# A change to a kernel

A Trainium2 kernel in Tile. Each change is traced through the code before it is run; then its result is given, and at the end why.

## The inputs

From the reference program:

~~~python
kernel_name = 'mk_seq_preln_d2_jaxref_r8_639f72'
~~~

The reference program's inputs, by name, type and shape:

~~~text
L0_attn_x: float32 [16, 512, 128]
L0_attn_W_in: float32 [512, 128]
L0_attn_conv_w: float32 [256, 1, 4]
L0_attn_conv_b: float32 [256]
L0_attn_A_log: float32 [256, 16]
L0_attn_D: float32 [256]
L0_attn_W_out: float32 [128, 256]
L0_ffn_Wp: float32 [128, 128]
L0_ffn_bp: float32 [128]
L0_ffn_We: float32 [8, 128, 128]
L0_ffn_be: float32 [8, 128]
L0_ffn_Vg: float32 [8, 128, 64]
L1_attn_W_DQ: float32 [128, 32]
L1_attn_W_UQ: float32 [32, 128]
L1_attn_W_QR: float32 [32, 64]
L1_attn_W_DKV: float32 [128, 32]
L1_attn_W_UK: float32 [32, 128]
L1_attn_W_UV: float32 [32, 128]
L1_attn_W_KR: float32 [128, 4]
L1_attn_W_O: float32 [128, 128]
L1_ffn_w1_w: float32 [512, 128]
L1_ffn_w1_s: float32 [512]
L1_ffn_w2_w: float32 [512, 128]
L1_ffn_w2_s: float32 [512]
L1_ffn_h1_w: float32 [512, 512]
L1_ffn_h1_s: float32 [512]
L1_ffn_h2_w: float32 [512, 512]
L1_ffn_h2_s: float32 [512]
L1_ffn_w3_w: float32 [128, 512]
L1_ffn_w3_s: float32 [128]
~~~

## The kernel

This version passes the check below. Parts that the changes do not touch are left out, as marked.

~~~python
import math
from contextlib import ExitStack
import concourse.bass as bass
import concourse.tile as tile
from concourse import mybir, bass_isa
from concourse.masks import make_identity
from concourse._compat import with_exitstack
F32 = mybir.dt.float32
F32R = mybir.dt.float32r
AF = mybir.ActivationFunctionType
ALU = mybir.AluOpType
AX = mybir.AxisListType
PSUM = bass.MemoryType.PSUM
P = 128
NB = 16
S = 512
NT = S // P
DM = 128
# ... lines 19 to 28 stand in the diff
        getattr(inst, "ins", inst), getattr(prev, "ins", prev).name,
        mybir.DependencyInfo(mybir.DependencyClass.NoSync, mybir.DependencyReason.DATA),
        reason="table order",
    )
@with_exitstack
def kernel_body(
    ctx: ExitStack,
    tc: tile.TileContext,
    x: bass.AP,
    w_in: bass.AP,
    conv_row: bass.AP,
    ssm_vec: bass.AP,
    w_out: bass.AP,
    vgt: bass.AP,
    wexp: bass.AP,
    bexp: bass.AP,
    w_lat: bass.AP,
    w_q: bass.AP,
    w_k: bass.AP,
    sel: bass.AP,
    w_uv: bass.AP,
    w_o: bass.AP,
    tab_k: bass.AP,
    tab_q: bass.AP,
    w12: bass.AP,
    h1: bass.AP,
    h2: bass.AP,
    w3: bass.AP,
    ffn_vec: bass.AP,
    out: bass.AP,
):
    nc = tc.nc
    xr = x.rearrange("(b t p) d -> b p t d", p=P, t=NT)
    outr = out.rearrange("(b t p) d -> b p t d", p=P, t=NT)
# ... lines 63 to 102 stand in the diff
        for t in range(NT):
            nc.vector.bn_stats(st[:, t, :], xt[:, t, :])
        for t in range(NT):
            nc.vector.bn_aggr(mv[:, t, :], st[:, t, :])
        ve = ln.tile([P, NT], F32, tag="ve", name=f"ve_{name}")
        nc.vector.tensor_scalar_add(ve, mv[:, :, 1], EPS)
        rstd = ln.tile([P, NT], F32, tag="rstd", name=f"rstd_{name}")
        nc.gpsimd.tensor_tensor(rstd, ve, mhalf, ALU.pow)
        xn = ln.tile([P, NT, DM], F32, tag="xn", name=f"xn_{name}")
        for t in range(NT):
            nc.vector.tensor_scalar(
                xn[:, t, :], xt[:, t, :], mv[:, t, 0:1], rstd[:, t : t + 1],
                ALU.subtract, ALU.mult,
            )
        ps = psum.tile([P, S], F32, tag="msc", name=f"lnT_{name}")
        for t in range(NT):
            nc.tensor.transpose(ps[:, t * P : (t + 1) * P], xn[:, t, :], ident)
        return ps
    rw = []
    wn = []
# ... lines 123 to 329 stand in the diff
        shape = list(src.shape)
        parts = [ffnw.tile(shape, F32R, tag=f"{name}{i}", name=f"{name}{i}") for i in range(2)]
        flat = [p.rearrange("p k c -> p (k c)") if len(shape) == 3 else p for p in parts]
        sf = src.rearrange("p k c -> p (k c)") if len(shape) == 3 else src
        for c in range(0, sf.shape[1], S):
            st = stage.tile([P, S], F32, tag="wst", name=f"{name}st{c}")
            nc.sync.dma_start(out=st, in_=sf[:, c : c + S])
            nc.gpsimd.tensor_copy(flat[0][:, c : c + S], st)
            nc.gpsimd.tensor_sub(flat[1][:, c : c + S], st, flat[0][:, c : c + S].bitcast(F32))
        return parts
    wst = ctx.enter_context(tc.tile_pool(name="wst", bufs=1))
    w12p = load_parts(w12, "w12", wst)
    h1p = load_parts(h1, "h1", wst)
    h2p = load_parts(h2, "h2", wst)
    w3p = load_parts(w3, "w3", wst)
    with ExitStack() as sc:
        work = sc.enter_context(tc.tile_pool(name="workC", bufs=2))
        esb = sc.enter_context(tc.tile_pool(name="esb", bufs=3))
        psum = sc.enter_context(tc.tile_pool(name="psC", bufs=1, space=PSUM))
        cmask2 = work.tile([P, 2, P], F32, tag="cmask2", name="cmask2", bufs=1)
        nc.gpsimd.memset(cmask2, 1.0)
        nc.gpsimd.affine_select(
            out=cmask2, in_=cmask2, pattern=[[0, 2], [1, P]], compare_op=ALU.is_ge,
            fill=0.0, base=0, channel_multiplier=-1,
        )
        vts = []
        for i in range(2):
            v = work.tile([P, NT, NH, 32], F32, tag=f"v{i}", name=f"v{i}", bufs=1)
            nc.gpsimd.memset(v, 0.0)
            nc.gpsimd.memset(v[:, :, :, DH : DH + 1], 1.0)
            vts.append(v)
        def project(b, got):
            ps = layernorm_t(xs[b], psum, f"c{b}")
            xT = work.tile([P, S], F32, tag="xT", name=f"xT{b}")
            nc.scalar.copy(xT, ps)
            yield
            pl = psum.tile([96, S], F32, tag="msc", name=f"pl{b}")
            nc.tensor.matmul(pl, wlat_sb, xT, start=True, stop=True)
            cc = work.tile([96, S], F32, tag="cc", name=f"cc{b}")
            nc.vector.tensor_mul(cc, pl, tabk_sb)
            yield
            pq = psum.tile([P, S], F32, tag="msc", name=f"pq{b}")
            nc.tensor.matmul(pq, wq_sb[64:96, 0:P], cc[64:96, :], start=True, stop=True)
            qr = work.tile([P, S], F32, tag="qr", name=f"qr{b}")
            nc.vector.tensor_mul(qr, pq, tabq_sb)
            yield
            v = vts[b % 2]
            pv = psum.tile([P, NT, NH, DH], F32, tag="msc", name=f"pv{b}")
            for t in range(NT):
                nc.tensor.matmul(
                    pv[:, t, :, :], cc[0:32, t * P : (t + 1) * P], wuv_sb,
                    start=True, stop=True,
                )
            nc.scalar.copy(
                v.rearrange("p t h d -> p (t h) d")[:, :, 0:DH],
                pv.rearrange("p t h d -> p (t h) d"),
            )
            yield
            qT = work.tile([P, 4, S], F32, tag="qT", name=f"qT{b}")
            kT = work.tile([P, 4, S], F32, tag="kT", name=f"kT{b}")
            got.extend([qT, kT, v])
            for g in range(4):
                pq = psum.tile([P, S], F32, tag="msc", name=f"pqg{b}_{g}")
                nc.tensor.matmul(
                    pq, wq_sb[64:96, (1 + g) * P : (2 + g) * P], cc[64:96, :],
                    start=True, stop=False,
                )
                nc.tensor.matmul(
                    pq, sel_sb[:, g * P : (g + 1) * P], qr, start=False, stop=True
                )
                nc.scalar.copy(qT[:, g, :], pq)
                yield
                pk = psum.tile([P, S], F32, tag="msc", name=f"pkg{b}_{g}")
                nc.tensor.matmul(
                    pk, wk_sb[:, g * P : (g + 1) * P], cc[0:40, :], start=True, stop=True
                )
                nc.vector.tensor_copy(kT[:, g, :], pk)
                yield
        OFF = [0, 512, 1024, 896]
        NCOL = 1280
        def scores(b, got, heads):
            qT, kT, _ = got
            pss = [
                psum.tile([P, 3 * S], F32, tag="sc", name=f"sc{b}_{h}", bufs=2) for h in heads
            ]
            for j in range(NT):
                for h, ps in zip(heads, pss):
                    g, r = h // 4, 32 * (h % 4)
                    nc.tensor.matmul(
                        ps[:, OFF[j] : OFF[j] + S - j * P],
                        kT[r : r + 32, g, j * P : (j + 1) * P],
                        qT[r : r + 32, g, j * P :],
                        start=True, stop=True, tile_position=(r, 0),
                    )
            es = []
            for h, ps in zip(heads, pss):
                e = esb.tile([P, NCOL], F32, tag="e", name=f"e{b}_{h}")
                nc.vector.tensor_scalar(e, ps[:, 0:NCOL], 80.0, -80.0, ALU.min, ALU.max)
                nc.scalar.activation(e, e, AF.Exp, scale=RSQ)
                for lo, step in ((0, S), (896, P)):
                    d = e[:, lo : lo + 2 * step].rearrange("p (a c) -> p a c", c=step)
                    nc.gpsimd.tensor_mul(d[:, :, 0:P], d[:, :, 0:P], cmask2)
                es.append(e)
            return es
        def values(av, got, heads, es):
            v = got[2]
            for j in range(NT):
                for h, e in zip(heads, es):
                    r = 32 * (h % 4)
                    nc.tensor.matmul(
                        av[r : r + 32, j * P :], v[:, j, h, :],
                        e[:, OFF[j] : OFF[j] + S - j * P],
                        start=(j == 0), stop=(j == NT - 1), tile_position=(0, r),
                    )
        def normalise(b, g, av, attn):
            oT = work.tile([P, S], F32, tag="oT", name=f"oT{b}_{g}")
            nc.scalar.copy(oT, av)
            pn = psum.tile([P, NT, 4, 32], F32, tag="msc", name=f"pn{b}_{g}")
            for t in range(NT):
                nc.tensor.transpose(pn[:, t, :, :], oT[:, t * P : (t + 1) * P], ident)
            rs = work.tile([P, NT, 4], F32, tag="rs", name=f"rs{b}_{g}")
            nc.vector.reciprocal(rs, pn[:, :, :, DH])
            nc.vector.tensor_mul(
                attn.rearrange("p t (h d) -> p t h d", d=DH)[:, :, 4 * g : 4 * g + 4, :],
                pn[:, :, :, 0:DH],
                rs.unsqueeze(3).to_broadcast([P, NT, 4, DH]),
            )
        def attend(b, got, nextp):
            attn = work.tile([P, NT, DM], F32, tag="attn", name=f"attn{b}")
            avs = {}
            last = None
            def finish(heads, es):
                g = heads[0] // 4
                if g not in avs:
                    avs[g] = psum.tile([P, S], F32, tag="av", name=f"av{b}_{g}")
                values(avs[g], got, heads, es)
                if heads[1] % 4 == 3:
                    normalise(b, g, avs[g], attn)
            for pr in range(NH // 2):
                heads = [2 * pr, 2 * pr + 1]
                es = scores(b, got, heads)
                if last is not None:
                    finish(*last)
                last = (heads, es)
                for _ in range(2):
                    next(nextp, None)
            finish(*last)
            for _ in nextp:
                pass
            pt = psum.tile([P, S], F32, tag="msc", name=f"pt{b}")
            for t in range(NT):
                nc.tensor.transpose(pt[:, t * P : (t + 1) * P], attn[:, t, :], ident)
            aT = work.tile([P, S], F32, tag="aT", name=f"aT{b}")
            nc.scalar.copy(aT, pt)
            po = psum.tile([P, NT, DM], F32, tag="msc", name=f"poc{b}")
            for t in range(NT):
                nc.tensor.matmul(
                    po[:, t, :], aT[:, t * P : (t + 1) * P], wo_sb, start=True, stop=True
                )
            nc.vector.tensor_add(xs[b], po, xs[b])
        got = []
        for _ in project(0, got):
            pass
        for b in range(NB):
            ngot = []
            nextp = project(b + 1, ngot) if b + 1 < NB else iter(())
            attend(b, got, nextp)
            got = ngot
    with ExitStack() as sd:
        work = sd.enter_context(tc.tile_pool(name="workD", bufs=2))
# ... lines 500 to 531 stand in the diff
                work.tile([P, 4, S], F32R, tag=f"hin{i}", name=f"hin{b}_{i}", bufs=3)
                for i in range(2)
# ... lines 534 to 551 stand in the diff
                work.tile([P, 4, S], F32R, tag=f"hin{i}", name=f"h{li}_{b}_{i}", bufs=3)
                for i in range(2)
# ... lines 554 to 573 stand in the diff
            for t in range(NT):
                nc.tensor.transpose(pt[:, t, :], oT[:, t * P : (t + 1) * P], ident)
            ot = work.tile([P, NT, DM], F32, tag="ot", name=f"ot{b}")
            nc.vector.tensor_add(ot, pt, xs[b])
            nc.sync.dma_start(out=outr[b], in_=ot)
        NPR = NB // 2
        xin, hin = {}, {}
        for b in (0, 1):
            xin[b] = stage_in(b)
        for b in (0, 1):
            hin[b] = stage_gate(b, xin[b])
        for p in range(NPR):
            bs = (2 * p, 2 * p + 1)
            nx = (2 * p + 2, 2 * p + 3) if p + 1 < NPR else ()
            for b in bs:
                hin[b] = stage_hid(b, 2, h1p, hin[b])
            for b in nx:
                xin[b] = stage_in(b)
            for b in bs:
                hin[b] = stage_hid(b, 3, h2p, hin[b])
            for b in nx:
                hin[b] = stage_gate(b, xin[b])
            for b in bs:
                stage_out(b, hin[b])
def _rope_tables():
    import numpy as np
    inv = (np.float32(10000.0) ** (-np.arange(0, 4, 2, dtype=np.float32) / np.float32(4))).astype(np.float32)
    ang = (np.arange(S, dtype=np.float32)[:, None] * inv).astype(np.float32).astype(np.float64)
    cos = np.repeat(np.cos(ang).T, 2, axis=0)
    sin = np.repeat(np.sin(ang).T, 2, axis=0)
    sin[0::2] = -sin[0::2]
    return cos.astype(np.float32), sin.astype(np.float32)
def _layout(i):
    import numpy as np
    f = np.float32
    swap = [1, 0, 3, 2]
    cos, sin = _rope_tables()
    a = {}
    a["x"] = i["L0_attn_x"].reshape(NB * S, DM)
    a["w_in"] = i["L0_attn_W_in"].T
    a["conv_row"] = i["L0_attn_conv_w"][:, 0, :].T.reshape(NK * 256)
    a["ssm_vec"] = np.concatenate(
        [
            i["L0_attn_conv_b"].reshape(2, P).T,
            i["L0_attn_D"].reshape(2, P).T,
            i["L0_attn_A_log"].reshape(2, P, NS).transpose(1, 0, 2).reshape(P, 2 * NS),
        ],
        axis=1,
    )
    a["w_out"] = i["L0_attn_W_out"].T.reshape(2, P, DM).transpose(1, 0, 2)
    a["vgt"] = i["L0_ffn_Vg"].transpose(2, 0, 1)
    a["wexp"] = np.concatenate(
        [i["L0_ffn_Wp"].T, i["L0_ffn_We"].transpose(2, 0, 1).reshape(DM, NE * DM)], axis=1
    )
    a["bexp"] = np.concatenate([i["L0_ffn_be"], i["L0_ffn_bp"][None]], axis=0)
    kr = i["L1_attn_W_KR"]
    lat = np.zeros((DM, 96), f)
    lat[:, 0:32] = i["L1_attn_W_DKV"]
# ... lines 632 to 634 left out
    a["w_lat"] = lat
# ... lines 636 to 644 left out
    sel = np.zeros((P, 4, 4, 32), f)
    for d in range(4):
        wk[32 + d, :, :, DH + d] = 1.0
        wk[36 + d, :, :, DH + d] = 1.0
        for h in range(NH):
            sel[4 * h + d, h // 4, h % 4, DH + d] = 1.0
            sel[64 + 4 * h + d, h // 4, h % 4, DH + d] = 1.0
    a["w_q"] = wq.reshape(32, 5 * P)
    a["w_k"] = wk.reshape(40, 4 * P)
    a["sel"] = sel.reshape(P, 4 * P)
    a["w_uv"] = i["L1_attn_W_UV"]
    a["w_o"] = i["L1_attn_W_O"]
# ... lines 657 to 661 left out
    a["tab_k"] = tk
    a["tab_q"] = np.concatenate([np.tile(cos, (NH, 1)), np.tile(sin, (NH, 1))], axis=0)
# ... lines 664 to 666 left out
    a["w3"] = i["L1_ffn_w3_w"].T.reshape(4, P, DM).transpose(1, 0, 2)
# ... lines 668 to 672 left out
def kernel(**inputs):
# ... lines 674 to 679 left out
    arrays, args = {}, []
    for name, a in _layout({k: _np.asarray(v) for k, v in inputs.items()}).items():
        arrays[f"in_{name}_dram"] = a
        args.append(nc.dram_tensor(f"in_{name}_dram", a.shape, _mybir.dt.from_np(a.dtype), kind="ExternalInput").ap())
    args.append(nc.dram_tensor("out_0_dram", (NB * S, DM), F32, kind="ExternalOutput").ap())
    with _tile.TileContext(nc) as tc:
        kernel_body(tc, *args)
    r = _run(nc, [arrays], core_ids=[0])
    return r.results[0]["out_0_dram"].reshape(NB, S, DM)
~~~

## The check

Each version is built for the chip and then run in the instruction-level simulator with its race detector on. The run must end, and the outputs must be finite and agree with the reference within bounds. A version can fail by a data race, a semaphore race, a deadlock, NaN or inf, wrong values, a read of memory that it has not written, or a refusal by the build. The simulator fills memory that was never written with NaN and refuses most reads of bytes that still belong to an earlier tile. Tile gives a tile its slot at its first write; tiles of one tag take their slots in the order in which the code first writes them, while other ready work may be reordered; a deadlock over slots is found when the kernel is built.

## Change 1, to the kernel above

~~~diff
--- before.py
+++ after.py
@@ -19,10 +19,14 @@
 NS = 16
 NK = 4
 NE = 8
-NG = 4
 NH = 16
 DH = 8
 EPS = 1e-5
+GROUPS = [list(range(0, 8)), list(range(8, 14)), [14, 15]]
+SUMS = (4, 4, 4, 4)
+NHT = 8
+S3AT = (2, 3, 4, 5, 7, 9, 11, 13, 15)
+S1AT = (14, 15, 20)
 RSQ = 1.0 / math.sqrt(12.0)
 def after(tc, inst, prev):
     tc.add_manual_dep(
@@ -63,40 +67,40 @@
     const = ctx.enter_context(tc.tile_pool(name="const", bufs=1))
     persist = ctx.enter_context(tc.tile_pool(name="persist", bufs=1))
     ln = ctx.enter_context(tc.tile_pool(name="ln", bufs=2))
+    dram = ctx.enter_context(tc.tile_pool(name="dram", bufs=1, space=bass.MemoryType.DRAM))
     def load(src, eng, name, shape=None, at=0, pool=const):
         t = pool.tile(list(shape or src.shape), F32, tag=name, name=name)
         n = src.shape[0]
         eng.dma_start(out=t[at : at + n], in_=src)
         return t
+    table = [None]
+    def act(*args, **kw):
+        i = nc.scalar.activation(*args, **kw)
+        if table[0] is not None:
+            after(tc, i, table[0])
+        table[0] = i
+        return i
+    def split(hi, lo, src):
+        nc.scalar.copy(hi, src)
+        nc.vector.tensor_sub(lo, src, hi.bitcast(F32))
+    PASSES = ((0, 0), (0, 1), (1, 0))
+    def products(pm, terms):
+        n = len(terms) * len(PASSES)
+        i = 0
+        for lp, rp in terms:
+            for a, c in PASSES:
+                nc.tensor.matmul(pm, lp[a], rp[c], start=(i == 0), stop=(i == n - 1))
+                i += 1
     xs = []
     for b in range(NB):
         xt = persist.tile([P, NT, DM], F32, tag=f"x{b}", name=f"x{b}")
         xs.append(xt)
     nc.sync.dma_start(out=xs[0], in_=xr[0])
-    win_sb = load(w_in, nc.sync, "win_sb")
-    cvw_sb = const.tile([P, NK, 256], F32, tag="cvw_sb", name="cvw_sb")
-    nc.gpsimd.dma_start(
-        out=cvw_sb.rearrange("p k c -> p (k c)"), in_=conv_row.partition_broadcast(P)
-    )
-    sv_sb = load(ssm_vec, nc.sync, "sv_sb")
-    wout_sb = load(w_out, nc.sync, "wout_sb")
-    vgt_sb = load(vgt, nc.sync, "vgt_sb")
-    for b in range(1, NB):
-        nc.sync.dma_start(out=xs[b], in_=xr[b])
+    nc.sync.dma_start(out=xs[1], in_=xr[1])
     ident = const.tile([P, P], F32, tag="ident", name="ident")
     make_identity(nc, ident)
     mhalf = const.tile([P, NT], F32, tag="mhalf", name="mhalf")
     nc.gpsimd.memset(mhalf, -0.5)
-    wexp_sb = load(wexp, nc.gpsimd, "wexp_sb")
-    bexp_sb = load(bexp, nc.gpsimd, "bexp_sb")
-    wlat_sb = load(w_lat, nc.gpsimd, "wlat_sb")
-    wq_sb = load(w_q, nc.gpsimd, "wq_sb", [96, w_q.shape[1]], at=64)
-    wk_sb = load(w_k, nc.gpsimd, "wk_sb")
-    sel_sb = load(sel, nc.gpsimd, "sel_sb")
-    wuv_sb = load(w_uv, nc.gpsimd, "wuv_sb")
-    wo_sb = load(w_o, nc.gpsimd, "wo_sb")
-    tabk_sb = load(tab_k, nc.gpsimd, "tabk_sb")
-    tabq_sb = load(tab_q, nc.gpsimd, "tabq_sb")
     def layernorm_t(xt, psum, name):
         st = ln.tile([P, NT, 6], F32, tag="st", name=f"st_{name}")
         mv = ln.tile([P, NT, 2], F32, tag="mv", name=f"mv_{name}")
@@ -123,207 +127,324 @@
     top1 = []
     waug = persist.tile([P, NB * NT, NE + 1], F32, tag="waug", name="waug")
     nc.gpsimd.memset(waug[:, :, NE : NE + 1], 1.0)
-    rmax = persist.tile([P, NB // NG], F32, tag="rmax", name="rmax")
-    ltri = const.tile([P, NE, NE], F32, tag="ltri", name="ltri")
-    nc.gpsimd.memset(ltri, 0.0)
-    for e in range(1, NE):
-        nc.gpsimd.memset(ltri[:, e, 0:e], 1.0)
-    with ExitStack() as xn2_scope:
-        xn2p = xn2_scope.enter_context(tc.tile_pool(name="xn2p", bufs=1))
-        xn2T = [None] * NB
-        gate = xn2_scope.enter_context(tc.tile_pool(name="gate", bufs=2))
-        with ExitStack() as sa:
-            wk1 = sa.enter_context(tc.tile_pool(name="wk1", bufs=1))
-            work = sa.enter_context(tc.tile_pool(name="work", bufs=2))
-            scan = sa.enter_context(tc.tile_pool(name="scan", bufs=4))
-            psum = sa.enter_context(tc.tile_pool(name="psA", bufs=2, space=PSUM))
-            wcv = wk1.tile([P, NK, 256], F32, tag="wcv", name="wcv")
+    rmax = persist.tile([P, len(GROUPS)], F32, tag="rmax", name="rmax")
+    xn2d = [
+        dram.tile([P, 2, S], F32, tag=f"xn2d{b}", name=f"xn2d{b}") for b in range(NB)
+    ]
+    with ExitStack() as sa:
+        wk1 = sa.enter_context(tc.tile_pool(name="wk1", bufs=1))
+        work = sa.enter_context(tc.tile_pool(name="work", bufs=2))
+        psum = sa.enter_context(tc.tile_pool(name="psA", bufs=2, space=PSUM))
+        mresp = [wk1.tile([P, NE, DM], F32R, tag=f"mres{i}", name=f"mres{i}") for i in range(2)]
+        wcvp = [wk1.tile([P, NK, 256], F32R, tag=f"wcv{i}", name=f"wcv{i}") for i in range(2)]
+        wrsp = [wk1.tile([P, 256], F32R, tag=f"wrs{i}", name=f"wrs{i}") for i in range(2)]
+        sv_sb = load(ssm_vec, nc.sync, "sv_sb", pool=wk1)
+        wout_sb = wk1.tile(list(w_out.shape), F32, tag="wout_sb", name="wout_sb")
+        na = wk1.tile([P, 2 * NS], F32, tag="na", name="na")
+        cb = sv_sb[:, 0:2]
+        dd = sv_sb[:, 2:4]
+        with ExitStack() as sp:
+            prep = sp.enter_context(tc.tile_pool(name="prep", bufs=1))
+            win_sb = load(w_in, nc.sync, "win_sb", pool=prep)
+            cvw_sb = prep.tile([P, NK, 256], F32, tag="cvw_sb", name="cvw_sb")
+            nc.gpsimd.dma_start(
+                out=cvw_sb.rearrange("p k c -> p (k c)"), in_=conv_row.partition_broadcast(P)
+            )
+            vgt_sb = load(vgt, nc.sync, "vgt_sb", pool=prep)
+            nc.sync.dma_start(out=wout_sb, in_=w_out)
             for k in range(NK):
-                nc.vector.tensor_mul(wcv[:, k, :], cvw_sb[:, k, :], win_sb[:, 0:256])
-            cb = sv_sb[:, 0:2]
-            dd = sv_sb[:, 2:4]
-            na = wk1.tile([P, 2 * NS], F32, tag="na", name="na")
-            nc.scalar.activation(na, sv_sb[:, 4 : 4 + 2 * NS], AF.Exp)
+                nc.vector.tensor_mul(cvw_sb[:, k, :], cvw_sb[:, k, :], win_sb[:, 0:256])
+            split(wcvp[0], wcvp[1], cvw_sb)
+            split(wrsp[0], wrsp[1], win_sb[:, 256:512])
+            act(na, sv_sb[:, 4 : 4 + 2 * NS], AF.Exp)
             nc.vector.tensor_scalar_mul(na, na, -1.0)
-            mres = wk1.tile([P, NE, DM], F32, tag="mres", name="mres")
+            mres = prep.tile([P, NE, DM], F32, tag="mres", name="mres")
             for e in range(NE):
-                pm = psum.tile([P, DM], F32, tag="msc", name=f"pm{e}")
+                pm = psum.tile([P, DM], F32, tag="mm", name=f"pm{e}", bufs=3)
                 nc.tensor.matmul(pm, vgt_sb[:, e, :], vgt_sb[:, e, :], start=True, stop=True)
                 nc.vector.tensor_sub(mres[:, e, :], ident, pm)
-            def stage1(b):
+            split(mresp[0], mresp[1], mres)
+        for b in range(2, NB):
+            nc.sync.dma_start(out=xs[b], in_=xr[b])
+        gate = sa.enter_context(tc.tile_pool(name="gate", bufs=1))
+        onec = wk1.tile([P, 2, 32], F32, tag="onec", name="onec")
+        nc.gpsimd.memset(onec, 0.0)
+        for r in range(2):
+            nc.gpsimd.memset(onec[:, r, r : r + 1], 1.0)
+        NAT, NBX = 4, 3
+        ats, bxs, xnps = [], [], []
+        for i in range(NAT):
+            a_ = wk1.tile([P, 2, S + 1], F32, tag=f"at{i}", name=f"at{i}")
+            nc.gpsimd.memset(a_[:, :, S : S + 1], 0.0)
+            ats.append(a_)
+        for i in range(NBX):
+            a_ = wk1.tile([P, 2, S + 1], F32, tag=f"bx{i}", name=f"bx{i}")
+            nc.gpsimd.memset(a_[:, :, S : S + 1], 0.0)
+            bxs.append(a_)
+        for i in range(2):
+            pair = [
+                wk1.tile([P, S + 4], F32R, tag=f"xnp{i}_{j}", name=f"xnp{i}_{j}") for j in range(2)
+            ]
+            for j in range(2):
+                nc.gpsimd.memset(pair[j][:, 0:4].bitcast(F32), 0.0)
+            xnps.append(pair)
+        count = {"at": 0, "bx": 0}
+        def stage1(p):
+            xc = [work.tile([P, 2, S], F32, tag="xc", name=f"xc{p}_{h}", bufs=3) for h in range(2)]
+            sres = [work.tile([P, 2, S], F32, tag="sres", name=f"sres{p}_{h}", bufs=3) for h in range(2)]
+            for i in range(2):
+                b = 2 * p + i
                 ps = layernorm_t(xs[b], psum, f"a{b}")
-                xnT = work.tile([P, S + NK - 1], F32, tag="xnT", name=f"xnT{b}")
-                nc.gpsimd.memset(xnT[:, 0 : NK - 1], 0.0)
-                nc.scalar.copy(xnT[:, NK - 1 :], ps)
-                xc = work.tile([P, 2, S], F32, tag="xc", name=f"xc{b}")
-                sres = work.tile([P, 2, S], F32, tag="sres", name=f"sres{b}")
+                xnp = xnps[i]
+                split(xnp[0][:, 4 : S + 4], xnp[1][:, 4 : S + 4], ps)
+                yield
+            for i in range(2):
+                xnp = xnps[i]
                 for h in range(2):
-                    pc = psum.tile([P, S], F32, tag="cv", name=f"pc{b}_{h}")
-                    for k in range(NK):
-                        nc.tensor.matmul(
-                            pc, wcv[:, k, h * P : (h + 1) * P], xnT[:, k : k + S],
-                            start=(k == 0), stop=(k == NK - 1),
-                        )
-                    nc.scalar.activation(xc[:, h, :], pc, AF.Silu, bias=cb[:, h : h + 1])
-                for h in range(2):
-                    pr = psum.tile([P, S], F32, tag="cv", name=f"pr{b}_{h}")
-                    nc.tensor.matmul(
-                        pr, win_sb[:, (2 + h) * P : (3 + h) * P], xnT[:, NK - 1 :],
-                        start=True, stop=True,
-                    )
-                    nc.scalar.activation(sres[:, h, :], pr, AF.Silu)
-                ex = work.tile([P, 2, S], F32, tag="ex", name=f"ex{b}")
-                nc.scalar.activation(ex, xc, AF.Exp, scale=-1.0)
-                nc.scalar.activation(ex, ex, AF.Ln, bias=1.0)
-                delta = ex
-                nc.gpsimd.tensor_add(delta, ex, xc)
-                bx = work.tile([P, 2, S], F32, tag="bx", name=f"bx{b}")
-                nc.gpsimd.tensor_mul(bx, xc, xc)
-                return xc, sres, delta, bx
-            def stage2(b, s1):
-                xc, sres, delta, bx = s1
-                for h in range(2):
-                    ys = psum.tile([P, S], F32, tag="ys", name=f"ys{b}_{h}")
-                    for n in range(NS):
-                        at = scan.tile([P, S], F32, tag="at", name=f"at{b}_{h}_{n}")
-                        nc.scalar.activation(
-                            at, delta[:, h, :], AF.Exp,
+                    pc = psum.tile([P, S], F32, tag="mm", name=f"pc{p}_{i}_{h}", bufs=3)
+                    products(pc, [
+                        ([w[:, k, h * P : (h + 1) * P] for w in wcvp],
+                         [x[:, k + 1 : k + 1 + S] for x in xnp])
+                        for k in range(NK)
+                    ])
+                    act(xc[h][:, i, :], pc, AF.Silu, bias=cb[:, h : h + 1])
+                    pr = psum.tile([P, S], F32, tag="mm", name=f"pr{p}_{i}_{h}", bufs=3)
+                    products(pr, [
+                        ([w[:, h * P : (h + 1) * P] for w in wrsp],
+                         [x[:, 4 : 4 + S] for x in xnp])
+                    ])
+                    act(sres[h][:, i, :], pr, AF.Silu)
+            delta, bx = [], []
+            for h in range(2):
+                d = work.tile([P, 2, S], F32, tag="delta", name=f"delta{p}_{h}", bufs=3)
+                act(d, xc[h], AF.Exp, scale=-1.0)
+                delta.append(d)
+            for h in range(2):
+                act(delta[h], delta[h], AF.Ln, bias=1.0)
+                nc.vector.tensor_add(delta[h], delta[h], xc[h])
+                q = bxs[count["bx"] % NBX]
+                count["bx"] += 1
+                nc.scalar.activation(q[:, :, 0:S], xc[h], AF.Square)
+                bx.append(q)
+            s1s[p] = (xc, sres, delta, bx)
+            yield
+        def stage2(p):
+            xc, sres, delta, bx = s1s[p]
+            for h in range(2):
+                ys = [
+                    psum.tile([P, S], F32, tag="ys", name=f"ys{p}_{h}_{i}", bufs=3)
+                    for i in range(2)
+                ]
+                hts = []
+                n = 0
+                for gi, g in enumerate(SUMS):
+                    hs = []
+                    for j in range(g):
+                        at = ats[count["at"] % NAT]
+                        count["at"] += 1
+                        act(
+                            at[:, :, 0:S], delta[h], AF.Exp,
                             scale=na[:, h * NS + n : h * NS + n + 1],
                         )
-                        ht = scan.tile([P, S], F32, tag="ht", name=f"ht{b}_{h}_{n}")
+                        ht = work.tile([P, 2 * (S + 1)], F32, tag="ht", name=f"ht{p}_{h}_{n}", bufs=NHT)
                         nc.vector.tensor_tensor_scan(
-                            ht, at, bx[:, h, :], 0.0, ALU.mult, ALU.add
+                            ht[:, 0 : 2 * S + 1],
+                            at.rearrange("p i s -> p (i s)")[:, 0 : 2 * S + 1],
+                            bx[h].rearrange("p i s -> p (i s)")[:, 0 : 2 * S + 1],
+                            0.0, ALU.mult, ALU.add,
                         )
-                        nc.tensor.matmul(ys, ident, ht, start=(n == 0), stop=(n == NS - 1))
+                        n += 1
+                        hs.append(ht)
+                        if j % 2 == 1:
+                            nc.gpsimd.dma_start(
+                                out=hs[j - 1][:, 0 : 2 * S + 1], in_=ht[:, 0 : 2 * S + 1],
+                                accum_op=ALU.add,
+                            )
+                        if j == 3:
+                            nc.gpsimd.dma_start(
+                                out=hs[0][:, 0 : 2 * S + 1], in_=hs[2][:, 0 : 2 * S + 1],
+                                accum_op=ALU.add,
+                            )
+                        if j == g - 1:
+                            for i in range(2):
+                                nc.tensor.matmul(
+                                    ys[i], ident, hs[0][:, i * (S + 1) : i * (S + 1) + S],
+                                    start=(gi == 0), stop=(gi == len(SUMS) - 1),
+                                )
                         yield
-                    nc.vector.tensor_mul(sres[:, h, :], ys, sres[:, h, :])
+                for i in range(2):
+                    nc.vector.tensor_mul(sres[h][:, i, :], ys[i], sres[h][:, i, :])
                     nc.vector.scalar_tensor_tensor(
-                        sres[:, h, :], sres[:, h, :], dd[:, h : h + 1], xc[:, h, :],
+                        sres[h][:, i, :], sres[h][:, i, :], dd[:, h : h + 1], xc[h][:, i, :],
                         ALU.add, ALU.mult,
                     )
-            n2 = [None]
-            def stage3(b, y):
+        n2 = [None]
+        first = {g[0]: gi for gi, g in enumerate(GROUPS)}
+        last = {g[-1]: gi for gi, g in enumerate(GROUPS)}
+        def stage3(p):
+            sres = s1s[p][1]
+            for i in range(2):
+                b = 2 * p + i
                 po = psum.tile([P, NT, DM], F32, tag="msc", name=f"po{b}")
                 for t in range(NT):
                     for h in range(2):
                         nc.tensor.matmul(
-                            po[:, t, :], y[:, h, t * P : (t + 1) * P], wout_sb[:, h, :],
+                            po[:, t, :], sres[h][:, i, t * P : (t + 1) * P], wout_sb[:, h, :],
                             start=(h == 0), stop=(h == 1),
                         )
                 nc.vector.tensor_add(xs[b], po, xs[b])
+                yield
                 ps = layernorm_t(xs[b], psum, f"b{b}")
-                xn2 = xn2p.tile([P, S], F32, tag=f"xn2_{b}", name=f"xn2_{b}")
-                nc.scalar.copy(xn2, ps)
-                xn2T[b] = xn2
-                if b % NG == 0:
-                    n2[0] = gate.tile([P, NG * NT, NE], F32, tag="n2", name=f"n2_{b}")
+                xn2 = work.tile([P, 2, S], F32R, tag="xn2", name=f"xn2_{b}")
+                split(xn2[:, 0, :], xn2[:, 1, :], ps)
+                nc.sync.dma_start(out=xn2d[b], in_=xn2.bitcast(F32))
+                yield
+                if b in first:
+                    n2[0] = gate.tile(
+                        [P, 8 * NT, NE], F32, tag="n2", name=f"n2_{b}"
+                    )
+                    n2g[first[b]] = n2[0]
+                pn = psum.tile([P, S], F32, tag="msc", name=f"pn{b}")
+                for r in range(2):
+                    sq = work.tile([P, 4, S], F32, tag="sq", name=f"sq{b}_{r}")
+                    for q in range(4):
+                        pg = psum.tile([P, S], F32, tag="mm", name=f"pg{b}_{r}_{q}", bufs=3)
+                        products(pg, [
+                            ([m[:, 4 * r + q, :] for m in mresp], [xn2[:, 0, :], xn2[:, 1, :]])
+                        ])
+                        nc.scalar.activation(sq[:, q, :], pg, AF.Square)
+                    yield
+                    for q in range(4):
+                        nc.tensor.matmul(
+                            pn[32 * q : 32 * q + 32, :], onec[:, r, :], sq[:, q, :],
+                            start=(r == 0), stop=(r == 1), tile_position=(0, 32 * q),
+                        )
+                nT = work.tile([P, S], F32, tag="nT", name=f"nT{b}", bufs=1)
+                nc.scalar.copy(nT, pn)
+                pt = psum.tile([P, NT, 4, 32], F32, tag="msc", name=f"pnt{b}")
                 for t in range(NT):
-                    pg = psum.tile([P, NE, DM], F32, tag="pg", name=f"pg{b}_{t}", bufs=1)
-                    for q in range(2):
-                        nc.tensor.matmul(
-                            pg[:, 4 * q : 4 * q + 4, :], xn2[:, t * P : (t + 1) * P],
-                            mres[:, 4 * q : 4 * q + 4, :], start=True, stop=True,
-                        )
-                    sq = work.tile([P, NE, DM], F32, tag="sq", name=f"sq{b}_{t}")
-                    nc.scalar.activation(sq, pg, AF.Square)
-                    nc.vector.tensor_reduce(
-                        n2[0][:, (b % NG) * NT + t, :], sq, AX.X, ALU.add
-                    )
-                if b % NG == NG - 1:
-                    route(b // NG, n2[0])
-            def route(g, nn):
-                G = NG * NT
-                sh3 = [P, G, NE]
-                nrm = gate.tile(sh3, F32, tag="nrm", name=f"nrm{g}")
-                nc.scalar.activation(nrm, nn, AF.Sqrt)
-                mn = gate.tile([P, G], F32, tag="mn", name=f"mn{g}")
-                nc.vector.tensor_reduce(mn, nrm, AX.X, ALU.min)
-                nc.vector.tensor_sub(nrm, nrm, mn.unsqueeze(2).to_broadcast(sh3))
-                nc.scalar.activation(nrm, nrm, AF.Exp, scale=-1.0)
-                sm = gate.tile([P, G], F32, tag="sm", name=f"sm{g}")
-                nc.vector.tensor_reduce(sm, nrm, AX.X, ALU.add)
-                nc.vector.reciprocal(sm, sm)
-                r = gate.tile(sh3, F32, tag="r", name=f"r{g}")
-                nc.vector.tensor_mul(r, nrm, sm.unsqueeze(2).to_broadcast(sh3))
-                nc.vector.tensor_reduce(rmax[:, g : g + 1], r, AX.XY, ALU.max)
-                sh4 = [P, G, NE, NE]
-                rj = r.unsqueeze(2).to_broadcast(sh4)
-                re = r.unsqueeze(3).to_broadcast(sh4)
-                eq = gate.tile(sh4, F32, tag="eq", name=f"eq{g}", bufs=1)
-                gt = gate.tile(sh4, F32, tag="gt", name=f"gt{g}", bufs=1)
-                nc.vector.tensor_tensor(eq, rj, re, ALU.is_equal)
-                nc.vector.tensor_tensor(gt, rj, re, ALU.is_gt)
-                nc.vector.tensor_mul(
-                    eq.rearrange("p g e j -> p g (e j)"),
-                    eq.rearrange("p g e j -> p g (e j)"),
-                    ltri.rearrange("p e j -> p (e j)").unsqueeze(1).to_broadcast([P, G, NE * NE]),
+                    nc.tensor.transpose(pt[:, t, :, :], nT[:, t * P : (t + 1) * P], ident)
+                gi = [k for k, g in enumerate(GROUPS) if b in g][0]
+                o = b - GROUPS[gi][0]
+                nc.vector.tensor_copy(
+                    n2[0][:, o * NT : (o + 1) * NT, :].rearrange("p t (r q) -> p t q r", r=2),
+                    pt[:, :, :, 0:2],
                 )
-                nc.vector.tensor_add(gt, gt, eq)
-                rank = gate.tile(sh3, F32, tag="rank", name=f"rank{g}")
-                nc.vector.tensor_reduce(rank, gt, AX.X, ALU.add)
-                w = persist.tile(sh3, F32, tag=f"w{g}", name=f"w{g}")
-                nc.vector.scalar_tensor_tensor(w, r, 1.0 / NE, r, ALU.is_gt, ALU.mult)
-                nc.vector.scalar_tensor_tensor(w, rank, 1.5, w, ALU.is_lt, ALU.mult)
-                sw = gate.tile([P, G], F32, tag="sw", name=f"sw{g}")
-                nc.vector.tensor_reduce(sw, w, AX.X, ALU.add)
-                nc.vector.scalar_tensor_tensor(sw, sw, 0.0, sw, ALU.is_equal, ALU.add)
-                nc.vector.reciprocal(sw, sw)
-                nc.vector.tensor_mul(w, w, sw.unsqueeze(2).to_broadcast(sh3))
-                t1 = persist.tile(sh3, F32, tag=f"t1_{g}", name=f"t1_{g}")
-                nc.vector.tensor_single_scalar(t1, rank, 0.5, ALU.is_lt)
-                wn.append(w)
-                top1.append(t1)
-            cur = stage1(0)
-            prev = None
-            for b in range(NB):
-                nxt = None
-                for i, _ in enumerate(stage2(b, cur)):
-                    if i == 2 and prev is not None:
-                        stage3(b - 1, prev)
-                    if i == 14 and b + 1 < NB:
-                        nxt = stage1(b + 1)
-                prev = cur[1]
-                cur = nxt
-            stage3(NB - 1, prev)
+                yield
+        n2g, s1s = {}, {}
+        def route(g):
+            nn = n2g[g]
+            G = len(GROUPS[g]) * NT
+            sh3 = [P, G, NE]
+            nrm = gate.tile([P, 8 * NT, NE], F32, tag="nrm", name=f"nrm{g}")[:, 0:G, :]
+            act(nrm, nn[:, 0:G, :], AF.Sqrt)
+            mn = gate.tile([P, G], F32, tag="mn", name=f"mn{g}")
+            nc.vector.tensor_reduce(mn, nrm, AX.X, ALU.min)
+            nc.vector.tensor_sub(nrm, nrm, mn.unsqueeze(2).to_broadcast(sh3))
+            act(nrm, nrm, AF.Exp, scale=-1.0)
+            sm = gate.tile([P, G], F32, tag="sm", name=f"sm{g}")
+            nc.vector.tensor_reduce(sm, nrm, AX.X, ALU.add)
+            nc.vector.reciprocal(sm, sm)
+            r = nrm
+            nc.vector.tensor_mul(r, nrm, sm.unsqueeze(2).to_broadcast(sh3))
+            nc.vector.tensor_reduce(rmax[:, g : g + 1], r, AX.XY, ALU.max)
+            rank = gate.tile([P, 8 * NT, NE], F32, tag="rank", name=f"rank{g}")[:, 0:G, :]
+            ge = gate.tile([P, 8 * NT, NE], F32, tag="ge", name=f"ge{g}")[:, 0:G, :]
+            for e in range(NE):
+                nc.vector.memset(rank[:, :, e : e + 1], float(NE - 1 - e))
+            for d in range(1, NE):
+                m = NE - d
+                nc.vector.tensor_tensor(
+                    ge[:, :, 0:m], r[:, :, 0:m], r[:, :, d:NE], ALU.is_ge
+                )
+                nc.vector.tensor_add(rank[:, :, d:NE], rank[:, :, d:NE], ge[:, :, 0:m])
+                nc.vector.tensor_sub(rank[:, :, 0:m], rank[:, :, 0:m], ge[:, :, 0:m])
+            w = waug[:, GROUPS[g][0] * NT : GROUPS[g][0] * NT + G, 0:NE]
+            nc.vector.scalar_tensor_tensor(w, r, 1.0 / NE, r, ALU.is_gt, ALU.mult)
+            nc.vector.scalar_tensor_tensor(w, rank, 1.5, w, ALU.is_lt, ALU.mult)
+            sw = gate.tile([P, G], F32, tag="sw", name=f"sw{g}")
+            nc.vector.tensor_reduce(sw, w, AX.X, ALU.add)
+            nc.vector.scalar_tensor_tensor(sw, sw, 0.0, sw, ALU.is_equal, ALU.add)
+            nc.vector.reciprocal(sw, sw)
+            nc.vector.tensor_mul(w, w, sw.unsqueeze(2).to_broadcast(sh3))
+            t1 = persist.tile(sh3, F32, tag=f"t1_{g}", name=f"t1_{g}")
+            nc.vector.tensor_single_scalar(t1, rank, 0.5, ALU.is_lt)
+            top1.append(t1)
+        NPR = NB // 2
+        for _ in stage1(0):
+            pass
+        for p in range(NPR):
+            s3 = stage3(p - 1) if p > 0 else iter(())
+            s1 = stage1(p + 1) if p + 1 < NPR else iter(())
+            for i, _ in enumerate(stage2(p)):
+                if i in S3AT:
+                    next(s3, None)
+                if i == S3AT[-1] and p > 0:
+                    for _ in s3:
+                        pass
+                    if 2 * p - 1 in last:
+                        route(last[2 * p - 1])
+                if i in S1AT:
+                    next(s1, None)
+        for _ in stage3(NPR - 1):
+            pass
+        route(len(GROUPS) - 1)
         gm = gate.tile([P, 1], F32, tag="gm", name="gm", bufs=1)
         nc.vector.tensor_reduce(gm, rmax, AX.X, ALU.max)
         gall = gate.tile([P, 1], F32, tag="gall", name="gall", bufs=1)
         nc.gpsimd.partition_all_reduce(gall, gm, P, bass_isa.ReduceOp.max)
         none = gate.tile([P, 1], F32, tag="none", name="none", bufs=1)
         nc.vector.tensor_single_scalar(none, gall, 1.0 / NE, ALU.is_le)
-        for g in range(NB // NG):
-            nc.vector.scalar_tensor_tensor(
-                waug[:, g * NG * NT : (g + 1) * NG * NT, 0:NE], top1[g], none, wn[g],
-                ALU.mult, ALU.add,
-            )
-        with ExitStack() as sb:
-            work = sb.enter_context(tc.tile_pool(name="workB", bufs=2))
-            psum = sb.enter_context(tc.tile_pool(name="psB", bufs=2, space=PSUM))
-            for b in range(NB):
-                pw = psum.tile([NE + 1, NT, P], F32, tag="msc", name=f"pw{b}")
-                for t in range(NT):
-                    nc.tensor.transpose(pw[:, t, :], waug[:, b * NT + t, :], ident)
-                wT = work.tile([NE + 1, NT, P], F32, tag="wT", name=f"wT{b}")
-                nc.scalar.copy(wT, pw)
-                for t in range(NT):
-                    lhs = xn2T[b][:, t * P : (t + 1) * P]
-                    pp = psum.tile([P, DM], F32, tag="pp", name=f"pp{b}_{t}")
-                    nc.tensor.matmul(pp, lhs, wexp_sb[:, 0:DM], start=True, stop=False)
-                    nc.tensor.matmul(pp, wT[:, t, :], bexp_sb, start=False, stop=True)
-                    pe = psum.tile([P, NE, DM], F32, tag="pe", name=f"pe{b}_{t}")
-                    for q in range(2):
-                        nc.tensor.matmul(
-                            pe[:, 4 * q : 4 * q + 4, :], lhs,
-                            wexp_sb[:, DM * (1 + 4 * q) : DM * (5 + 4 * q)],
-                            start=True, stop=True,
-                        )
-                    xt = xs[b][:, t, :]
-                    nc.vector.tensor_add(xt, pp, xt)
-                    for e in range(NE):
-                        nc.vector.scalar_tensor_tensor(
-                            xt, pe[:, e, :], waug[:, b * NT + t, e : e + 1], xt,
-                            ALU.mult, ALU.add,
-                        )
+        for g in range(len(GROUPS)):
+            o = GROUPS[g][0] * NT
+            w = waug[:, o : o + len(GROUPS[g]) * NT, 0:NE]
+            nc.vector.scalar_tensor_tensor(w, top1[g], none, w, ALU.mult, ALU.add)
+    cw = ctx.enter_context(tc.tile_pool(name="cw", bufs=1))
+    wexp_sb = load(wexp, nc.gpsimd, "wexp_sb", pool=cw)
+    bexp_sb = load(bexp, nc.gpsimd, "bexp_sb", pool=cw)
+    wlat_sb = load(w_lat, nc.gpsimd, "wlat_sb", pool=cw)
+    wq_sb = load(w_q, nc.gpsimd, "wq_sb", [96, w_q.shape[1]], at=64, pool=cw)
+    wk_sb = load(w_k, nc.gpsimd, "wk_sb", pool=cw)
+    sel_sb = load(sel, nc.gpsimd, "sel_sb", pool=cw)
+    wuv_sb = load(w_uv, nc.gpsimd, "wuv_sb", pool=cw)
+    wo_sb = load(w_o, nc.gpsimd, "wo_sb", pool=cw)
+    tabk_sb = load(tab_k, nc.gpsimd, "tabk_sb", pool=cw)
+    tabq_sb = load(tab_q, nc.gpsimd, "tabq_sb", pool=cw)
+    with ExitStack() as sb:
+        work = sb.enter_context(tc.tile_pool(name="workB", bufs=2))
+        psum = sb.enter_context(tc.tile_pool(name="psB", bufs=2, space=PSUM))
+        wexpp = [work.tile([P, 9 * DM], F32R, tag=f"wexp{i}", name=f"wexp{i}", bufs=1) for i in range(2)]
+        split(wexpp[0], wexpp[1], wexp_sb)
+        for b in range(NB):
+            xn2 = work.tile([P, 2, S], F32R, tag="xn2", name=f"xn2b_{b}")
+            nc.sync.dma_start(out=xn2.bitcast(F32), in_=xn2d[b])
+            pw = psum.tile([NE + 1, NT, P], F32, tag="msc", name=f"pw{b}")
+            for t in range(NT):
+                nc.tensor.transpose(pw[:, t, :], waug[:, b * NT + t, :], ident)
+            wT = work.tile([NE + 1, NT, P], F32, tag="wT", name=f"wT{b}")
+            nc.scalar.copy(wT, pw)
+            for t in range(NT):
+                lhs = [xn2[:, i, t * P : (t + 1) * P] for i in range(2)]
+                xt = xs[b][:, t, :]
+                for g in range(3):
+                    pe = psum.tile([P, 3, DM], F32, tag="pe", name=f"pe{b}_{t}_{g}", bufs=6)
+                    pf = pe.rearrange("p e d -> p (e d)")
+                    rhs = [w[:, 3 * DM * g : 3 * DM * (g + 1)] for w in wexpp]
+                    n = 0
+                    for a_, c_ in PASSES:
+                        nc.tensor.matmul(pf, lhs[a_], rhs[c_], start=(n == 0), stop=(n == 2 and g > 0))
+                        n += 1
+                    if g == 0:
+                        nc.tensor.matmul(pe[:, 0, :], wT[:, t, :], bexp_sb, start=False, stop=True)
+                    for j in range(3):
+                        e = 3 * g + j - 1
+                        if e < 0:
+                            nc.vector.tensor_add(xt, pe[:, 0, :], xt)
+                        else:
+                            nc.vector.scalar_tensor_tensor(
+                                xt, pe[:, j, :], waug[:, b * NT + t, e : e + 1], xt,
+                                ALU.mult, ALU.add,
+                            )
     ffnw = ctx.enter_context(tc.tile_pool(name="ffnw", bufs=1))
     fv_sb = load(ffn_vec, nc.sync, "fv_sb", pool=ffnw)
     def load_parts(src, name, stage):
@@ -500,32 +621,10 @@
         psum = sd.enter_context(tc.tile_pool(name="psD", bufs=1, space=PSUM))
         def vec(i, m):
             return fv_sb[:, 4 * i + m : 4 * i + m + 1]
-        PASSES = ((0, 0), (0, 1), (1, 0))
-        def products(pm, wparts, wat, xparts, xat):
-            n = len(xat) * len(PASSES)
-            i = 0
-            for wsel, xsel in zip(wat, xat):
-                for wp, xp in PASSES:
-                    nc.tensor.matmul(
-                        pm, wsel(wparts[wp]), xsel(xparts[xp]),
-                        start=(i == 0), stop=(i == n - 1),
-                    )
-                    i += 1
-        table = [None]
-        def act(*args, **kw):
-            i = nc.scalar.activation(*args, **kw)
-            chain(i)
-        def chain(i):
-            if table[0] is not None:
-                after(tc, i, table[0])
-            table[0] = i
-        def split(src, hi, lo):
-            nc.scalar.copy(hi, src)
-            nc.vector.tensor_sub(lo, src, hi.bitcast(F32))
         def stage_in(b):
             ps = layernorm_t(xs[b], psum, f"d{b}")
             xp = [work.tile([P, S], F32R, tag=f"xT{i}", name=f"xTd{b}_{i}") for i in range(2)]
-            split(ps, xp[0], xp[1])
+            split(xp[0], xp[1], ps)
             return xp
         def stage_gate(b, xp):
             hp = [
@@ -534,18 +633,13 @@
             ]
             for m in range(4):
                 p1 = psum.tile([P, S], F32, tag="mm", name=f"p1_{b}_{m}", bufs=6)
-                products(
-                    p1, w12p, [lambda w, m=m: w[:, m * P : (m + 1) * P]], xp, [lambda x: x]
-                )
+                products(p1, [([w[:, m * P : (m + 1) * P] for w in w12p], xp)])
                 p2 = psum.tile([P, S], F32, tag="mm", name=f"p2_{b}_{m}", bufs=6)
-                products(
-                    p2, w12p, [lambda w, m=m: w[:, 512 + m * P : 512 + (m + 1) * P]],
-                    xp, [lambda x: x],
-                )
+                products(p2, [([w[:, 512 + m * P : 512 + (m + 1) * P] for w in w12p], xp)])
                 sg = work.tile([P, S], F32, tag="sg", name=f"sg{b}_{m}")
                 act(sg, p1, AF.Silu, scale=vec(0, m))
                 nc.vector.scalar_tensor_tensor(sg, p2, vec(1, m), sg, ALU.mult, ALU.mult)
-                split(sg, hp[0][:, m, :], hp[1][:, m, :])
+                split(hp[0][:, m, :], hp[1][:, m, :], sg)
             return hp
         def stage_hid(b, li, wp, xp):
             hp = [
@@ -554,20 +648,19 @@
             ]
             for m in range(4):
                 pm = psum.tile([P, S], F32, tag="mm", name=f"pm{li}_{b}_{m}", bufs=6)
-                products(
-                    pm, wp, [lambda w, k=k, m=m: w[:, k, m * P : (m + 1) * P] for k in range(4)],
-                    xp, [lambda x, k=k: x[:, k, :] for k in range(4)],
-                )
+                products(pm, [
+                    ([w[:, k, m * P : (m + 1) * P] for w in wp], [x[:, k, :] for x in xp])
+                    for k in range(4)
+                ])
                 g = work.tile([P, S], F32, tag="g", name=f"g{li}_{b}_{m}")
                 act(g, pm, AF.Gelu, scale=vec(li, m))
-                split(g, hp[0][:, m, :], hp[1][:, m, :])
+                split(hp[0][:, m, :], hp[1][:, m, :], g)
             return hp
         def stage_out(b, xp):
             po = psum.tile([P, S], F32, tag="po", name=f"pod{b}")
-            products(
-                po, w3p, [lambda w, k=k: w[:, k, :] for k in range(4)],
-                xp, [lambda x, k=k: x[:, k, :] for k in range(4)],
-            )
+            products(po, [
+                ([w[:, k, :] for w in w3p], [x[:, k, :] for x in xp]) for k in range(4)
+            ])
             oT = work.tile([P, S], F32, tag="oT", name=f"oTd{b}", bufs=1)
             nc.scalar.activation(oT, po, AF.Copy, scale=fv_sb[:, 16:17])
             pt = psum.tile([P, NT, DM], F32, tag="msc", name=f"ptd{b}")
~~~

### Trace

**Step 1. Hunks.**
- Constants: `NG` is removed; `GROUPS`, `SUMS`, `NHT=8`, `S3AT`, `S1AT` are added.
- Top: a DRAM pool is added, along with shared `act` (which chains every call with `after`), `split` and `products`. The weight loads move.
- Stage A is rewritten for pairs of batches: pools `wk1`, `work`, `prep`, `gate`, and PSUM tags `mm` (3), `ys` (3), `msc` (2). It has fixed `ats`, `bxs`, `xnps`, accumulating DMAs on `ht`, `xn2` sent to DRAM, and generators for stages 1 to 3.
- `route`: pairwise ranks, with weights written into `waug`.
- Weights go to pool `cw`. Stage B uses split `wexpp` and PSUM tag `pe` (6).
- Stage D: same arithmetic through the shared helpers, with the arguments of `split` reordered.

**Step 2. PSUM.** In `psA`, `mm` 3 + `ys` 3 + `msc` 2 = 8 banks. Each tile holds at most 512 fp32, i.e. 2 KiB. In `psB`, `msc` 2 + `pe` 6 = 8, with `pe` at 384 fp32. Both fit exactly.

**Step 3. SBUF in stage A, in bytes per partition, padded to 32.**
- const: 544.
- persist: 16·2048 + 2304 + 32 + 2048 = 37152.
- ln: 4480.
- wk1: 20000 for weights and small tiles, 4·4128 + 3·4128 for `at` and `bx`, 4·2080 for `xnp`; together 57216.
- work: `xc`, `sres`, `delta` 3·12288 = 36864; `ht` 8·4128 = 33024; `xn2` 8192; `sq` 16384; `nT` 2048; together 96512.
- prep: 2048 + 3·4096 = 14336.

The sum is 210240. The Trainium skill gives about 208 KiB usable, so about 2,600 are left. `gate` (about 4.6 KB) opens only after `prep` closes. It fits.

**Step 4. Scan over two batches.** Does state leak from the first image into the second? Elements 0..511 are image 0, and element 512 is the pad column. `memset(a_[:, :, S : S + 1], 0.0)` writes it for both `at` and `bx`, so the state there is 0·h + 0 = 0. Elements 513..1024 are image 1. The range `0 : 2*S+1` is 1025 long. The matmul reads `i*(S+1) : i*(S+1)+S`, which is 0..511 and 513..1024, all written.

**Step 5. Accumulating DMAs.** They are issued from GpSimd, where the Trainium skill places accumulation during DMA. At j=1, h0 += h1. At j=3, h2 += h3 and then h0 += h2. Are they ordered? The third reads `hs[2]` and writes `hs[0]`, both tracked tile accesses, so Tile places completion waits. A group of 4 leaves the whole sum in `hs[0]`. Eight `ht` slots hold two groups, and every release of an old group is written before the ninth tile.

**Step 6. Generator counts.** `stage2` yields 16 times per h, so i = 0..31. `stage3` yields 5 per batch, 10 in all: nine nexts at `S3AT`, then the drain at i=15. `stage1` yields 3 times, matched by i = 14, 15, 20. `s1s[p]` is stored before the third yield, so the next `stage2` finds it.

**Step 7. Slots of `xc` and `delta`, bufs=3.** By i=20 of `stage2(0)`, h=0 has finished. Its last `scalar_tensor_tensor` was written when the generator resumed after i=15. `xc1_0` takes the third slot and `xc1_1` takes that of `xc0_0`, whose last reader is already written and depends on nothing later. `delta1_1` follows `delta0_0` in the same way.

**Step 8. Slots of `sres`, bufs=3.** Is `sres` free as early as `xc`? Its last readers are not in `stage2` but in `stage3(p)`: `po[:, t, :], sres[h][:, i, t * P : (t + 1) * P], wout_sb[:, h, :]`. `stage3(0)` is created in trip p=1 and starts at i=2 there.

First writes of the tag run:
- `sres0_0` gets slot 0 and `sres0_1` slot 1, both in `stage1(0)`.
- `sres1_0` gets slot 2, at i=20 of `stage2(0)`.
- `sres1_1` comes in the same call, at `act(sres[h][:, i, :], pr, AF.Silu)` with i=0, h=1.

This fourth tile needs a slot while `sres0_0` and `sres0_1` still await `stage3(0)` and `sres1_0` is new. Four tiles are live at once over three slots.

**Step 9. Can the scheduler run `stage3(0)` ahead and free a slot?** To release `sres0_0`, the `po0` and `po1` matmuls must both run. `po0` sums h=0 and h=1, so it needs the final `sres0_1`. That comes from `nc.vector.tensor_mul(sres[h][:, i, :], ys[i], ...)` for h=1, which needs all 16 values n of h=1. `po1` also comes later in the `msc` tag, behind `lnT_b0`, `pn0` and `pnt0`, which themselves follow from `po0`.

At i=20 only n=0..4 of h=1 are written. The Exp for n=5..15 is issued by `act(at[:, :, 0:S], ...)` after the `stage1(1)` calls. `act` does `after(tc, i, table[0])`, a NoSync edge from each call to the one before, and the chain runs through the Silu into `sres1_1`. So Exp n=5 may not be scheduled before that Silu.

The circle is: Silu into `sres1_1` → slot of `sres0_0` → `po0`/`po1` → final `sres0_1` → `ys` of h=1 → Exp n=5..15 → Silu into `sres1_1`. Reordering other ready work does not break it, since each link is a data, slot or manual edge.

**Step 10. Does slot 1 or 2 come free instead?** `sres0_1` has the same readers in `stage3(0)`. `sres1_0` is read only in `stage2(1)` and later, which is chained behind the same acts. No slot opens.

**Step 11. Remaining places.**
- `bxs` (3 fixed tiles): `bx1_1` reuses the tile of `bx0_0`, whose scans are all written already.
- `route`: rank starts at 7−e, +1 for each earlier r ≥ its own, −1 for each later r not above its own. That is the number ahead, with ties going to the lower index. Group sizes 32, 24 and 8 fit the 32-row tiles.
- `onec`: column r of 32 is 1, so partition 32q+r holds expert 4r+q, and `"p t (r q) -> p t q r"` matches it.
- `wexpp`: chunk g=0, j=0 is the Wp block, and the bias matmul adds only there with `start=False` after the group's `start=True`.
- Stage D: the `split` arguments are reordered at every call.

**Step 12. Weighing.** Space, banks, scan and ranks close. The `sres` tag is short by one slot already at p=0, on every schedule, because the act chain forbids the only way round. The build's scheduling should stop there with no instruction able to proceed, before any simulation. The forecast is a deadlock over slots.

Verdict before the run: it deadlocks (chance of passing: 5 in 100).

### Result

The version deadlocked.

~~~text
DeadlockException: Deadlock detected!
Tile rank1_3884 (needed by I-3886, InstMemset from kernel.py::354) is waiting for a slot of tag 'rank' of pool 'gate' (bufs=1); all of that tag's slots are held by rank0_2410.
Tile sres1_1_428 (needed by I-551, InstActivation from kernel.py::78) is waiting for a slot of tag 'sres' of pool 'work' (bufs=3); all of that tag's slots are held by sres0_0_222, sres0_1_223, sres1_0_427.
Tile pc1_1_1_571 (needed by I-572, InstMatmult from kernel.py::92) is waiting for a slot of tag 'mm' of pool 'psA' (bufs=3); all of that tag's slots are held by pc1_1_0_552, pr1_0_1_547, pr1_1_0_566.
If the tiles on a line above must be live at the same time, raise bufs= for their tag or give some of them another tag.
  line 778, in kernel: with _tile.TileContext(nc) as tc:
~~~

## Trying a fix

Steps 8 and 9 found it: `sres1_1` wants a fourth slot of `sres` (bufs=3), held by `sres0_0`, `sres0_1`, `sres1_0`; the `rank` and `mm` lines follow. Four slots need 4096 bytes, above step 3's spare of about 2,600; `mres` can take the finished `cvw_sb` slot.

~~~diff
--- before.py
+++ after.py
@@ -159,5 +159,5 @@
             act(na, sv_sb[:, 4 : 4 + 2 * NS], AF.Exp)
             nc.vector.tensor_scalar_mul(na, na, -1.0)
-            mres = prep.tile([P, NE, DM], F32, tag="mres", name="mres")
+            mres = prep.tile([P, NE, DM], F32, tag="cvw_sb", name="mres")
             for e in range(NE):
                 pm = psum.tile([P, DM], F32, tag="mm", name=f"pm{e}", bufs=3)
@@ -192,5 +192,5 @@
         def stage1(p):
             xc = [work.tile([P, 2, S], F32, tag="xc", name=f"xc{p}_{h}", bufs=3) for h in range(2)]
-            sres = [work.tile([P, 2, S], F32, tag="sres", name=f"sres{p}_{h}", bufs=3) for h in range(2)]
+            sres = [work.tile([P, 2, S], F32, tag="sres", name=f"sres{p}_{h}", bufs=4) for h in range(2)]
             for i in range(2):
                 b = 2 * p + i
~~~

Four slots hold both pairs; `sres2_0` is first written after `stage3(0)` has been drained in trip 1, so no slot waits on later code. `mres` waits only for the products and `split` of `cvw_sb`, all written earlier. The total stays at 210240 bytes. The remaining tags look consistent in code order; the risk is a fault in values or in the build that the deadlock hid. Chance of passing: 79 in 100.

The patched version passed the check.

The run confirms the cure: the fourth `sres` slot ends the circle for the check, though nothing ran on a chip. It tested both hunks together; by step 3's count the extra slot alone would not fit. Only the extra slot costs 4096 bytes; four take 16384. `mres` does not wait "only" for the old slot: `tensor_sub(mres[:, e, :], ident, pm)` also needs `ident` and `pm`. Any overlap of `mres` with the `cvw_sb` split is given up.

## Why change 1 failed

The rule is that a slot is given at the first write and freed only after the tile's last use, so work that frees it may not be ordered behind the write that waits for it. Before the change, `stage3(b - 1, prev)` at i=2 came ahead of `stage1(b + 1)` at i=14 with one `sres` per batch: two live tiles, two slots, and no act chain in stage A.

On a chip. The build stops while the instructions are being ordered, so no program exists and nothing reaches a chip.

The trace in hindsight. Steps 8 and 9 decided it and hold: the fourth tile over three slots, and the act chain behind the Silu. The trace did not foresee the `mm` and `rank` waits, which went with the circle.

To carry over. When a software pipeline starts the next stage 1 before the current stage 2 ends, count the live tiles of each tag up to the stage that reads them last, here stage 3. Follow any chain of data, slot or manual edges that places the freeing work behind the waiting write.
